# A change to a kernel

A Trainium2 kernel in raw Bass. Each change is traced through the code before it is run; then its result is given, and at the end why.

## The inputs

From the reference program:

~~~python
kernel_name = 'mk_xattn_ffn_d1_seqx_r8_15c625'
~~~

The reference program's inputs, by name, type and shape:

~~~text
x: float32 [64, 128, 128]
ctx_1024: float32 [64, 120, 128]
mask_BxS2_bf0: bool [64, 120]
L0_xattn_wq: float32 [128, 128]
L0_xattn_bq: float32 [128]
L0_xattn_wk: float32 [128, 128]
L0_xattn_bk: float32 [128]
L0_xattn_wv: float32 [128, 128]
L0_xattn_bv: float32 [128]
L0_xattn_wo: float32 [128, 128]
L0_xattn_bo: float32 [128]
L0_ffn_gate_w: float32 [128, 8]
L0_ffn_bias: float32 [8]
L0_ffn_up_w: float32 [8, 128, 512]
L0_ffn_up_b: float32 [8, 512]
L0_ffn_down_w: float32 [8, 512, 128]
L0_ffn_down_b: float32 [8, 128]
L0_ffn_sw_up: float32 [128, 512]
L0_ffn_sb_up: float32 [512]
L0_ffn_sw_down: float32 [512, 128]
L0_ffn_sb_down: float32 [128]
~~~

## The kernel

This version passes the check below. Parts that the changes do not touch are left out, as marked.

~~~python
from contextlib import ExitStack
import numpy as np
import concourse.bass as bass
from concourse import mybir
F32 = mybir.dt.float32
F32R = mybir.dt.float32r
BF16 = mybir.dt.bfloat16
U8 = mybir.dt.uint8
I32 = mybir.dt.int32
ALU = mybir.AluOpType
ACT = mybir.ActivationFunctionType
AX = mybir.AxisListType
NB, LQ, LK, D = 64, 128, 120, 128
NE, FF = 8, 512
GB = 4
NG = NB // GB
T = GB * LQ
TK = GB * LK
BIG = float(2.0 ** 100)
EPS = 1e-5
SCALE = float(1.0 / np.sqrt(8.0))
TOK = NB * LQ
NT = 2 * TOK // T + NE - 1
REGION = TOK + T
XROWS = NE * REGION + (NE - 1) * T
RW = 140
R_W, R_F, R_ID, R_PAD = 128, 136, 137, 138
WW = 2064
W_UPL, W_DNH, W_DNL, W_UPB, W_DNB, W_F, W_OH = 512, 1024, 1536, 2048, 2052, 2053, 2056
LATE_BATCH = {
# ... lines 31 to 38 left out
LATE_GROUP = {
# ... lines 40 to 43 left out
LATE_PORTION = {
# ... lines 45 to 49 left out
TILE_FROM = (14.7, 40.06, 45.42, 68.76, 94.58, 231.86, 246.49, 347.29, 351.04, 363.66, 377.84)
PORTIONS = ((0, 2), (2, 4), (4, 6), (6, 8), (8, 10), (10, 12), (12, 14), (14, 15), (15, 16))
NPOR = len(PORTIONS)
PORTION_OF = [p for p, (a, z) in enumerate(PORTIONS) for _ in range(a, z)]
PB = 4 * max(z - a for a, z in PORTIONS)
NRB = 4
EARLY = len(TILE_FROM) - 1
TILES = ([("shared", n) for n in range(EARLY)] + [("routed", r) for r in range(NT)]
# ... lines 58 to 60 left out
FINS = [ti for ti, (kind, _) in enumerate(TILES) if kind == "shared"]
FIN_FROM, FIN_STEP, FIN_STEP_LAST = 20.0, 3.6, 2.6
NX, NP, RG, NWT, NXT, NWS, NYO, NF, NFX = 5, 8, 5, 4, 3, 7, 3, 10, 15
NFS = 5
C_ID, C_TRIL, C_PRIO, C_MJ, C_SEL, C_EPS = 0, 128, 256, 264, 268, 272
C_BASE, C_TAU, C_EO, C_REG, C_TOK, C_PAD, C_N = 274, 282, 322, 331, 340, 404, 408
KB = LK // 4
HW = 9
HEAD_AT = (0, 23, 46, 96)
RANK, SCAN = 18, 5
# ... lines 71 to 86 left out
def mask_constants():
    c = np.zeros((4, 32, 4, 128), np.float32)
    key = KB * np.arange(4)[None, :, None] + np.arange(KB)[:, None, None]
    c[:, 0:KB] = np.where(key > np.arange(128), -BIG, 0.0)
    c[:, KB] = 1.0
    one = np.zeros((4, 32, 32), np.float32)
    one[:, 0:KB, 0:KB] = np.eye(KB)
    return c.reshape(128, 512), one.reshape(128, 32)
def stage_order():
    plan = []
    end = 448.0
    def us(time, stage, n, i=0):
        plan.append((time, len(plan), stage, n, i))
    def at(slot, stage, n, i=0):
        us(7.0 * slot, stage, n, i)
    for slot, stage in ((-9, "km"), (-7.1, "zeros"), (-6.4, "masks"), (-6.3, "ids"), (-3.15, "zeros2"), (-3.1, "vis"), (-3.0, "bo")):
# ... lines 103 to 173 left out
        for (stage, i), time in zip((("er", 0), ("route", 0), ("route", 1), ("rank", 0), ("place", 0), ("route", 2)), times):
# ... lines 175 to 179 left out
    def quarter(x):
        if x < 4 * EARLY:
            ti = max(int(x // 4), 0)
            return end + TILE_FROM[ti] + (x / 4 - ti) * (TILE_FROM[ti + 1] - TILE_FROM[ti])
        return end + TILE_FROM[EARLY] + 1.6 * (x - 4 * EARLY)
    for ti, (kind, n) in enumerate(TILES):
        def on(k, stage, i=0, ti=ti):
            us(quarter(4 * ti + k), stage, ti, i)
# ... lines 188 to 203 left out
            on(8.9, "send")
    done, last = [], quarter(4 * len(TILES))
    for f, ti in enumerate(FINS):
        time = done[-1] + (FIN_STEP if done[-1] < last else FIN_STEP_LAST) if f else quarter(4 * LATE0) + FIN_FROM
        time = max(time, quarter(4 * ti + 9.0))
        done.append(time)
        load = done[f - NF] + .2 if f >= NF else quarter(4 * LATE0 + 9) + .01 * f
        plan.append((done[f - NFX] + .55 if f >= NFX else quarter(4 * LATE0) - 90 + 7 * f, len(plan), "f_x", f, 0))
        plan.append((load, len(plan), "f_load", f, 0))
        plan.append((time - 2.2, len(plan), "fsum", f, 0))
        plan.append((time - .4, len(plan), "sum", f, 0))
        plan.append((time, len(plan), "fin", f, 0))
        plan.append((time + .5, len(plan), "out", f, 0))
    return [(s, n, i) for _, _, s, n, i in sorted(plan)]
EMPTIES = {"xT": ("xTs", 1), "k": ("k", 1), "q": ("q", 1), "V": ("V", 1), "A": ("max", 4), "nmT": ("nmTs", 1),
           "B": ("exp", 4), "PV": ("us", 1), "tz": ("norm", 1), "tO": ("oTs", 1), "wo": ("x1", 1), "x2T": ("x2Ts", 1), "router": ("router", 1),
           "rank": ("place", 1), "up": ("gelu", 1), "down": ("ye", 1), "t_xT": ("t_xs", 1), "yT": ("yo", 1), "sum": ("fin", 1), "bo": ("bo", 1), "vis": ("vis", 1)}
def bank_table(order):
    scores, others, table = [(i, None) for i in range(5)], [(i, None) for i in range(5, 8)], {}
    freed_by = {v: k for k, (v, _) in EMPTIES.items()}
    tiles = False
    def pool(stage):
        return scores if tiles or stage in ("A", "B") else others
    for stage, n, i in order:
        if stage == "up" and not tiles:
            tiles = True
            scores += others
        if stage in EMPTIES and not (stage == "down" and i):
            table[stage, n, i] = [pool(stage).pop(0) for _ in range(EMPTIES[stage][1])]
        if stage in freed_by:
# ... lines 234 to 239 left out
def xattn_moe_kernel(nc, x, ctxT, mask, maskT, wqT, wkT, wvT, woT, bqT, bkT, bvT, bo, gate_w, gbias,
                     up_w, down_w, wtail, sw_up, sb_upT, sw_down, sb_downT, consts, causal, unit, out):
    m_dram = nc.dram_tensor("m_scratch", (NB, LK), BF16, kind="Internal").ap()
    x1_dram = nc.dram_tensor("x1_scratch", (TOK, D), F32, kind="Internal").ap()
    xs_dram = nc.dram_tensor("xs_scratch", (XROWS, RW), F32, kind="Internal").ap()
    y_dram = nc.dram_tensor("y_scratch", (2 * TOK + NT * T, D), F32, kind="Internal").ap()
    w_dram = nc.dram_tensor("w_scratch", (NE * 128, WW), F32, kind="Internal").ap()
    order = stage_order()
    bank_of = bank_table(order)
    def fin_group(f):
        return TILES[FINS[f]][1]
    with ExitStack() as ctx:
        def sb(name, shape, dt=F32):
            return ctx.enter_context(nc.sbuf_tensor(name, shape, dt))
        def sem(name):
            return ctx.enter_context(nc.semaphore(name))
        def f(ap):
            return ap.bitcast(F32)
        banks = [ctx.enter_context(nc.psum_tensor(f"bank{i}", [128, 512], F32)) for i in range(8)]
# ... lines 259 to 336 left out
        tab = sb("tab", [1, 2 * NT + NE], I32)
        padc = sb("padc", [128, 4, RW])
        wsh = sb("wsh", [128, W_UPB], F32R)
        shb = sb("shb", [128, 8])
        stg_ = [x2t[:, 12, :], x2t[:, 13, :]]
        wrow = x2t[:, 8:12, :].rearrange("p a b -> p (a b)")
        wtmp = sb("wtmp", [128, 4, NE])
        ws_ = [sb(f"ws{i}", [128, 4]) for i in range(NWS)]
        ti_ = [sb(f"ti{i}", [128, 4], I32) for i in range(NWS)]
        second = sb("second", [128, 4])
        place = sb("place", [128, 4])
        am = sb("am", [128, 4])
        ar = sb("ar", [128, 4])
        gf_ = [sb(f"gf{i}", [128, T]) for i in range(2)]
        ye_ = [sb(f"ye{i}", [128, T]) for i in range(2)]
        xh_ = [sb(f"xh{i}", [128, T], F32R) for i in range(2)]
        xl_ = [sb(f"xl{i}", [128, T], F32R) for i in range(2)]
        gh_ = [sb(f"gh{i}", [128, T], F32R) for i in range(RG)]
        gl_ = [sb(f"gl{i}", [128, T], F32R) for i in range(3)]
        with ExitStack() as attention:
            def asb(name, shape, dt=F32):
                return attention.enter_context(nc.sbuf_tensor(name, shape, dt))
            kblk_ = [asb(f"kblk{i}", [128, GB, 4, LK]) for i in range(2)]
            qblk_ = [asb(f"qblk{i}", [128, GB, 4, LQ]) for i in range(2)]
            vm_ = [asb(f"vm{i}", [128, GB, 4, 128]) for i in range(2)]
            prob = [asb(f"prob{i}", [128, 512]) for i in range(NP)]
            x2r_ = [asb(f"x2r{i}", [128, PB, RW]) for i in range(NRB)]
            x_ = [asb(f"x{i}", [128, GB, 128]) for i in range(NX)]
            kT_ = [asb(f"kT{i}", [128, TK]) for i in range(3)]
        def room(name, floats, used):
            if floats > used:
                sb(name, [128, floats - used])
        xt_ = [sb(f"xt{i}", [128, 4, RW]) for i in range(NXT)]
        wt_ = [sb("wt0", [128, WW], F32R)]
        fx_ = [sb(f"fx{i}", [128, GB, 128]) for i in range(NFX - 7)]
        room("room_k", 2 * 16 * (LK + LQ), NXT * 4 * RW + WW + (NFX - 7) * T)
        yo_ = [sb(f"yo{i}", [128, 4, 128]) for i in range(NYO)]
        fa_ = [sb(f"fa{i}", [128, GB, 128]) for i in range(NF - 8)]
        fb_ = [sb(f"fb{i}", [128, GB, 128]) for i in range(NF - 8)]
        room("room_v", 2 * 16 * 128, (NYO + 2 * NF - 16) * T)
        fx_ += [sb(f"fx{i}", [128, GB, 128]) for i in range(NFX - 7, NFX - 4)]
        fs_ = [sb(f"fs{i}", [128, GB, 128]) for i in range(NFS)]
        room("room_p", NP * 512, (NFS + 3) * T)
        wt_ += [sb(f"wt{1 + i}", [128, WW], F32R) for i in range(2)]
        room("room_r", NRB * PB * RW, 2 * WW)
        wt_.append(sb("wt3", [128, WW], F32R))
        room("room_x", NX * T, WW)
        fa_ = [f(wt_[i // 2][:, 1024 * (i % 2):1024 * (i % 2) + T]).rearrange("p (b h) -> p b h", b=GB) for i in range(8)] + fa_
        fb_ = [f(wt_[i // 2][:, 1024 * (i % 2) + T:1024 * (i % 2) + 2 * T]).rearrange("p (b h) -> p b h", b=GB) for i in range(8)] + fb_
        fx_ += [qT_[i][:, :].rearrange("p (b h) -> p b h", b=GB) for i in range(2)]
        fx_ += [xT[:, :].rearrange("p (b h) -> p b h", b=GB), xhat]
        gl_ += [sb(f"gl{i}", [128, T], F32R) for i in range(3, RG)]
        d_con, d_cau, d_qk, d_small, d_vis, d_km8, d_km, d_sh, d_wtl, d_trash = map(
            sem, ("d_con", "d_cau", "d_qk", "d_small", "d_vis", "d_km8", "d_km", "d_sh", "d_wtl", "d_trash"))
        d_x = [sem(f"d_x{i}") for i in range(NX)]
        d_cx = [sem(f"d_cx{i}") for i in range(2)]
        d_m = [sem(f"d_m{i}") for i in range(2)]
        d_x1 = [sem(f"d_x1_{i}") for i in range(NX)]
        d_kb = [sem(f"d_kb{i}") for i in range(2)]
        d_qb = [sem(f"d_qb{i}") for i in range(2)]
        d_stg, d_wst, d_pad = map(sem, ("d_stg", "d_wst", "d_pad"))
        d_y = [sem(f"d_y{i}") for i in range(NYO)]
        d_sc = [sem(f"d_sc{i}") for i in range(NRB)]
        d_t = [sem(f"d_t{i}") for i in range(NXT)]
        d_wt = [sem(f"d_wt{i}") for i in range(NWT)]
        d_f = [sem(f"d_f{i}") for i in range(NF)]
        d_fx, d_fx2 = sem("d_fx"), sem("d_fx2")
        d_out, d_out0 = sem("d_out"), sem("d_out0")
        p_set, p_vz, p_kb, p_qb, p_rs1, p_rs2, p_xb, p_cut, p_wl, p_fs = map(
            sem, ("p_set", "p_vz", "p_kb", "p_qb", "p_rs1", "p_rs2", "p_xb", "p_cut", "p_wl", "p_fs"))
        v_set, v_msk, v_id, v_bob, v_km, v_vis, v_poi = map(sem, ("v_set", "v_msk", "v_id", "v_bob", "v_km", "v_vis", "v_poi"))
        v_st1, v_ag1, v_ve1, v_nb1, v_st2, v_ag2, v_ve2, v_nb2 = map(
            sem, ("v_st1", "v_ag1", "v_ve1", "v_nb1", "v_st2", "v_ag2", "v_ve2", "v_nb2"))
        v_mx, v_nh, v_nm, v_nT, v_rc, v_on, v_x1, v_z = map(
            sem, ("v_mx", "v_nh", "v_nm", "v_nT", "v_rc", "v_on", "v_x1", "v_z"))
        v_top, v_pos, v_idx, v_pad, v_bar, v_tab = map(sem, ("v_top", "v_pos", "v_idx", "v_pad", "v_bar", "v_tab"))
        v_xl, v_id2, v_wm, v_ws, v_lo, v_ye, v_yo, v_fin = map(
            sem, ("v_xl", "v_id2", "v_wm", "v_ws", "v_lo", "v_ye", "v_yo", "v_fin"))
        a_id, a_xh1, a_xT, a_K, a_Q, a_V, a_ex, a_U, a_oc, a_oT, a_xh2, a_x2T, a_er, a_wh, a_xh, a_ge, a_hi = map(
            sem, ("a_id", "a_xh1", "a_xT", "a_K", "a_Q", "a_V", "a_ex", "a_U", "a_oc", "a_oT", "a_xh2", "a_x2T", "a_er", "a_wh", "a_xh", "a_ge", "a_hi"))
        m_vis, m_bo, m_xT, m_K, m_Q, m_V, m_A, m_nT, m_B, m_PV, m_tz, m_tO, m_wo, m_x2T, m_rt, m_rk = map(
            sem, ("m_vis", "m_bo", "m_xT", "m_K", "m_Q", "m_V", "m_A", "m_nT", "m_B", "m_PV", "m_tz", "m_tO", "m_wo", "m_x2T", "m_rt", "m_rk"))
        m_tx, m_up, m_dn, m_yT, m_fs = map(sem, ("m_tx", "m_up", "m_dn", "m_yT", "m_fs"))
        def scattered(p):
            return 16 * sum(2 * GB * (z - a) for q, (a, z) in enumerate(PORTIONS) if q < p and q % NRB == p % NRB)
        block = ctx.enter_context(nc.Block())
        @block.sync
        def _(e):
            def load_x(n):
                e.dma_start(x_[n % NX][:, :, :], x[GB * n:GB * n + GB].rearrange("b q d -> q b d")).then_inc(d_x[n % NX], 16)
            def load_m(n):
                for g in range(4):
                    e.dma_start(mrow_[n % 2][32 * g + KB:32 * g + KB + 1, :, :, :],
                                m_dram[GB * n:GB * n + GB].rearrange("b (c k) -> b c k", c=4).unsqueeze(0)).then_inc(d_m[n % 2], 16)
            def load_ctx(n):
                e.dma_start(cx_[n % 2][:, :], ctxT[:, TK * n:TK * n + TK]).then_inc(d_cx[n % 2], 16)
# ... lines 433 to 451 left out
            def set_up():
                load_m(1)
                e.dma_start(shb[:, 0:4], sb_upT).then_inc(d_sh, 16)
                e.dma_start(shb[:, 4:5], sb_downT).then_inc(d_sh, 16)
                e.dma_start(w_dram[:, W_UPB:WW], wtail).then_inc(d_wtl, 16)
                e.wait_ge(v_set, 1)
                for r in range(NE - 1):
                    e.dma_start(xs_dram[NE * REGION + T * r:NE * REGION + T * r + T].rearrange("(p c) w -> p c w", c=4),
                                padc[:, :, :]).then_inc(d_trash, 16)
            for stage, n, i in order:
# ... lines 462 to 522 left out
                elif stage == "t_loadw":
                    r = TILES[n][1]
                    if r == 0:
                        e.wait_ge(d_wst, 16 * NE)
                        e.wait_ge(d_wtl, 16)
                        e.wait_ge(a_xh2, GB * NG)
                        for q in range(NX):
                            e.wait_ge(d_x1[q], 16 * ((NG - 1 - q) // NX + 1))
                    if r >= NWT:
                        e.wait_ge(v_ye, n - NWT + 1)
                    row = e.value_load(tab[0:1, NT + r:NT + r + 1], min_val=0, max_val=128 * (NE - 1))
                    e.dma_start(f(wt_[r % NWT][:, :]), w_dram[bass.ds(row, 128)]).then_inc(d_wt[r % NWT], 16)
                elif stage == "f_x":
                    ff, g = n, fin_group(n)
                    if ff == 0:
# ... lines 538 to 540 left out
                        for r in range(NX):
                            e.wait_ge(d_x1[r], 16 * ((NG - 1 - r) // NX + 1))
                    rows = x1_dram[T * g:T * g + T].rearrange("(b q) d -> q b d", b=GB)
                    if ff < NFX:
                        e.dma_start(fx_[ff][:, :, :], rows).then_inc(d_fx, 16)
                    else:
                        e.wait_ge(d_out0, 16 * (NG - NFX))
                        e.dma_start(fx_[ff - NFX][:, :, :], rows).then_inc(d_fx2, 16)
                elif stage == "f_load":
                    ff, g = n, fin_group(n)
                    if ff == 0:
                        for q in range(NYO):
                            e.wait_ge(d_y[q], 64 * ((NT - 1 - q) // NYO + 1))
                    if ff == 0:
                        e.wait_ge(v_ye, R0 + NT)
                    if ff >= NF:
                        e.wait_ge(p_fs, ff - NF + 1)
                    for c, dst in enumerate((fa_, fb_)):
                        e.dma_start(dst[ff % NF][:, :, :], y_dram[TOK * c + T * g:TOK * c + T * g + T]
                                    .rearrange("(b q) d -> q b d", b=GB)).then_inc(d_f[ff % NF], 16)
                elif stage == "out":
                    ff, g = n, fin_group(n)
                    e.wait_ge(v_fin, 7 * (ff + 1))
                    e.dma_start(out[GB * g:GB * g + GB].rearrange("b q d -> q b d"), fx_[ff % NFX][:, :, :]).then_inc(d_out0 if ff < NG - NFX else d_out, 16)
            e.wait_ge(d_out0, 16 * (NG - NFX))
            e.wait_ge(d_out, 16 * NFX)
        @block.scalar
        def _(e):
            e.wait_ge(d_con, 16)
            e.activation(identb[:, :], ident, ACT.Copy).then_inc(a_id, 1)
            for stage, n, i in order:
                k = 4 * n + i
                if stage == "w_split":
                    hi = wsh if n == NE else wrow.bitcast(F32R)
                    if n and n < NE:
                        e.wait_ge(d_wst, 16 * n)
                    e.wait_ge(d_stg, 32 * (n + 1))
                    e.activation(hi[:, 0:FF], stg_[0], ACT.Copy).then_inc(a_wh, 1)
                    e.activation(hi[:, W_DNH:W_DNH + FF], stg_[1], ACT.Copy).then_inc(a_wh, 1)
                elif stage == "xhat":
                    e.wait_ge(v_nb1, n + 1)
                    e.wait_ge(m_xT, n)
                    for b in range(GB):
                        e.activation(xhat[:, b, :], x_[n % NX][:, b, :], ACT.Identity, scale=rstd_[n % 2][:, b:b + 1],
                                     bias=nb_[n % 2][:, b:b + 1]).then_inc(a_xh1, 1)
                elif stage == "xTs":
                    bk = banks[bank_of["xT", n, 0][0][0]]
                    e.wait_ge(m_xT, n + 1)
                    e.wait_ge(m_Q, n)
                    e.activation(xT[:, :], bk[:, :], ACT.Copy).then_inc(a_xT, 1)
                elif stage == "k":
                    bk = banks[bank_of["k", n, 0][0][0]]
                    if n == 0:
                        e.wait_ge(d_qk, 64)
                    e.wait_ge(m_K, n + 1)
                    e.wait_ge(m_B, 16 * max(n - 2, 0))
                    e.activation(kT_[n % 3][:, :], bk[:, 0:TK], ACT.Identity, bias=bqk[:, 1:2]).then_inc(a_K, 1)
                elif stage == "q":
                    bk = banks[bank_of["q", n, 0][0][0]]
                    e.wait_ge(m_Q, n + 1)
                    e.wait_ge(m_A, 16 * max(n - 1, 0))
                    if n > 1:
                        e.wait_ge(d_qb[n % 2], 64 * (n // 2))
                    e.activation(qT_[n % 2][:, :], bk[:, :], ACT.Identity, bias=bqk[:, 0:1]).then_inc(a_Q, 1)
                elif stage == "V":
                    bk = banks[bank_of["V", n, 0][0][0]]
                    e.wait_ge(m_V, n + 1)
                    e.wait_ge(p_vz, 4)
                    e.wait_ge(m_PV, 4 * max(n - 1, 0))
                    e.activation(vm_[n % 2][0:LK, :, :, :].rearrange("p b g (j s) -> p (b g j) s", s=32)[:, :, 0:8],
                                 bk[0:LK, :].rearrange("p (h d) -> p h d", d=8), ACT.Copy).then_inc(a_V, 1)
# ... lines 612 to 626 left out
                elif stage == "exp":
                    t = GB * n + i // 2
                    for g in (2 * (i % 2), 2 * (i % 2) + 1):
# ... lines 630 to 636 left out
                        e.activation(prob[u % NP][0:LK, :], banks[bi][0:LK, :], ACT.Exp, scale=sc[0:LK, 0:1],
                                     bias=padb[0:LK, t:t + 1]).then_inc(a_ex, 1)
                elif stage == "xh2":
                    p = PORTION_OF[n]
# ... lines 641 to 644 left out
                    for b in range(GB):
                        e.activation(x2r_[p % NRB][:, a + b, 0:128], x_[n % NX][:, b, :], ACT.Identity, scale=rstd2_[n % 2][:, b:b + 1],
                                     bias=nb2_[n % 2][:, b:b + 1]).then_inc(a_xh2, 1)
                elif stage == "x2Ts":
                    bk = banks[bank_of["x2T", n, 0][0][0]]
                    e.wait_ge(m_x2T, n + 1)
                    if n == 8:
                        e.wait_ge(d_wst, 16 * NE)
                        e.wait_ge(p_wl, 2 * (NE + 1))
                    e.activation(x2t[:, n, :], bk[:, :], ACT.Copy).then_inc(a_x2T, 1)
                elif stage == "er":
                    a, z = GB * PORTIONS[n][0], GB * PORTIONS[n][1]
                    e.wait_ge(v_z, PORTIONS[n][1])
                    e.activation(er[:, a:z, :], er[:, a:z, :], ACT.Exp, scale=-1.0).then_inc(a_er, 1)
                elif stage == "t_xs":
                    if n > 1:
# ... lines 661 to 665 left out
                    else:
                        e.wait_ge(a_x2T, r + 1)
                        src = x2t[:, r, :]
                    e.activation(xh_[n % 2][:, :], src, ACT.Copy).then_inc(a_xh, 1)
                elif stage == "gelu":
                    e.wait_ge(m_up, k + 1)
                    if k == 0:
                        e.wait_ge(d_sh, 32)
                    if k >= 2:
                        e.wait_ge(v_lo, k - 1)
                    kind, r = TILES[n]
                    bias = f(wt_[r % NWT][:, W_UPB + i:W_UPB + i + 1]) if kind == "routed" else shb[:, i:i + 1]
                    e.activation(gf_[k % 2][:, :], banks[bank_of["up", n, i][0][0]][:, :], ACT.Gelu, bias=bias).then_inc(a_ge, 1)
                elif stage == "hi":
                    e.wait_ge(a_ge, k + 1)
                    if k >= RG:
                        e.wait_ge(m_dn, k - RG + 1)
                    e.activation(gh_[k % RG][:, :], gf_[k % 2][:, :], ACT.Copy).then_inc(a_hi, 1)
        @block.vector
        def _(e):
            def layer_norm_stats(n, src, stats, agg, var, s_st, s_ag, s_ve, s_rs, s_nb):
                e.wait_ge(s_nb, n)
                for b in range(GB):
                    e.bn_stats(stats[:, b, :], src[:, b, :]).then_inc(s_st, 1)
                e.wait_ge(s_st, 4 * (n + 1))
                for b in range(GB):
                    e.bn_aggr(agg[:, b, :], stats[:, b, :]).then_inc(s_ag, 1)
                e.wait_ge(s_ag, 4 * (n + 1))
                e.wait_ge(s_rs, n)
                e.tensor_scalar(var[:, :], agg[:, :, 1], EPS, None, ALU.add).then_inc(s_ve, 1)
            for stage, n, i in order:
                t = GB * n + i
                k = 4 * n + i
                if stage == "max":
                    t = GB * n + i // 2
                    for g in (2 * (i % 2), 2 * (i % 2) + 1):
# ... lines 702 to 704 left out
                        e.tensor_reduce(nm[:, g, i // 2, :], bk[:, 0:480].rearrange("p (j k) -> p j k", j=4),
                                        AX.X, ALU.max, negate=True).then_inc(v_mx, 1)
                elif stage == "km":
                    e.wait_ge(d_km8, 16)
                    e.tensor_scalar(km[:, :], km8[:, :].bitcast(U8), -BIG, None, ALU.mult).then_inc(v_km, 1)
                elif stage == "masks":
                    e.wait_ge(d_cau, 32)
# ... lines 712 to 714 left out
                elif stage == "ids":
                    e.wait_ge(d_con, 16)
                    e.tensor_copy(trilb[:, :], con[:, C_TRIL:C_TRIL + 128]).then_inc(v_id, 1)
                    e.tensor_copy(selb[:, :, :], con[:, C_SEL:C_SEL + 4].unsqueeze(2).to_broadcast([128, GB, LK])).then_inc(v_id, 1)
                    e.wait_ge(p_set, 5)
                    e.tensor_copy(padc[:, :, R_ID], con[:, C_PAD:C_PAD + 4]).then_inc(v_set, 1)
                elif stage == "vis":
                    e.wait_ge(d_vis, 16)
                    e.tensor_scalar(vis[0:LK, :], visu[0:LK, :], -1.0, 1.0, ALU.mult, ALU.add).then_inc(v_vis, 1)
                    bk = banks[bank_of["vis", 0, 0][0][0]]
                    e.wait_ge(m_vis, 1)
                    e.tensor_reduce(pt_[:, 0:1], bk[:, 64:128], AX.X, ALU.add).then_inc(v_poi, 1)
                    e.tensor_scalar(pz[:, :], bk[:, 0:64], 0.0, 3e38, ALU.is_equal, ALU.mult).then_inc(v_poi, 1)
                    e.wait_ge(v_poi, 2)
                    e.tensor_scalar(pt_[:, 1:2], pt_[:, 0:1], 0.0, None, ALU.is_gt).then_inc(v_poi, 1)
                    e.wait_ge(v_poi, 3)
                    e.tensor_scalar(pt_[:, 0:1], pt_[:, 1:2], -1.0, 1.0, ALU.mult, ALU.add).then_inc(v_poi, 1)
                    e.tensor_scalar(sc[:, :], pt_[:, 1:2], SCALE, None, ALU.mult).then_inc(v_poi, 1)
                    e.tensor_scalar(poison, pz[:, :], pt_[:, 1:2], 10.0, ALU.mult, ALU.mult).then_inc(v_poi, 1)
# ... lines 734 to 792 left out
                elif stage == "route":
                    a, z = GB * PORTIONS[n][0], GB * PORTIONS[n][1]
                    N = z - a
                    r0 = RANK * n
                    def bc(v):
                        return v[:, 0:N].unsqueeze(2).to_broadcast([128, N, NE])
                    prio = con[:, C_PRIO:C_PRIO + 8].unsqueeze(1).to_broadcast([128, N, NE])
                    S1, S2, EQ, M = s1[:, 0:N, :], s2[:, 0:N, :], eq[:, 0:N, :], Mb[:, 0:N, :]
                    def first_of(at, src, m, pm, hot):
                        e.wait_ge(v_top, r0 + at)
                        e.tensor_reduce(m[:, 0:N], src, AX.X, ALU.max).then_inc(v_top, 1)
                        e.wait_ge(v_top, r0 + at + 1)
                        e.tensor_tensor(EQ, src, bc(m), ALU.is_equal).then_inc(v_top, 1)
                        e.wait_ge(v_top, r0 + at + 2)
                        e.tensor_tensor(EQ, EQ, prio, ALU.mult).then_inc(v_top, 1)
                        e.wait_ge(v_top, r0 + at + 3)
                        e.tensor_reduce(pm[:, 0:N], EQ, AX.X, ALU.max).then_inc(v_top, 1)
                        e.wait_ge(v_top, r0 + at + 4)
                        e.tensor_tensor(oh[:, hot, 0:N, :], EQ, bc(pm), ALU.is_equal).then_inc(v_top, 1)
# ... lines 812 to 842 left out
                elif stage == "place":
                    a, z = GB * PORTIONS[n][0], GB * PORTIONS[n][1]
                    N = z - a
# ... lines 846 to 912 left out
                elif stage == "t_w":
# ... lines 914 to 917 left out
                    e.tensor_tensor(wtmp[:, :, :], xt_[r % NXT][:, :, R_W:R_W + 8],
                                    f(wt_[r % NWT][:, W_OH:W_OH + 8]).unsqueeze(1).to_broadcast([128, 4, NE]), ALU.mult).then_inc(v_wm, 1)
                    e.tensor_scalar(second[:, :], xt_[r % NXT][:, :, R_F], f(wt_[r % NWT][:, W_F:W_F + 1]), float(TOK),
                                    ALU.not_equal, ALU.mult).then_inc(v_wm, 1)
                    e.scalar_tensor_tensor(out=place[:, :], in0=xt_[r % NXT][:, :, R_PAD], scalar=float(T * r), in1=xt_[r % NXT][:, :, R_ID],
                                           op0=ALU.mult, op1=ALU.add).then_inc(v_wm, 1)
                    e.wait_ge(v_wm, 3 * (r + 1))
                    if r >= NWS:
                        e.wait_ge(v_yo, r - NWS + 1)
                        e.wait_ge(d_y[(r - NWS) % NYO], 64 * ((r - NWS) // NYO + 1))
                    e.tensor_tensor(ti_[r % NWS][:, :], place[:, :], second[:, :], ALU.add).then_inc(v_id2, 1)
                    e.tensor_reduce(ws_[r % NWS][:, :], wtmp[:, :, :], AX.X, ALU.add).then_inc(v_ws, 1)
                elif stage == "lo":
                    e.wait_ge(a_hi, k + 1)
                    if k == 3:
                        e.wait_ge(m_B, 4 * NB)
# ... lines 934 to 936 left out
                elif stage == "ye":
# ... lines 938 to 940 left out
                    if kind == "routed":
                        if r > 1:
                            e.wait_ge(m_yT, r - 1)
                        e.tensor_scalar(ye_[r % 2][:, :], bk[:, :], f(wt_[r % NWT][:, W_DNB:W_DNB + 1]), None, ALU.add).then_inc(v_ye, 1)
                    else:
                        e.tensor_scalar(x2t[:, r, :], bk[:, :], shb[:, 4:5], 0.1, ALU.add, ALU.mult).then_inc(v_ye, 1)
                elif stage == "yo":
                    r = TILES[n][1]
                    bk = banks[bank_of["yT", n, 0][0][0]][:, :].rearrange("p (c h) -> p c h", c=4)
                    e.wait_ge(m_yT, r + 1)
                    if r == 0:
                        e.wait_ge(m_PV, NB)
                    if r >= NYO:
                        e.wait_ge(d_y[r % NYO], 64 * (r // NYO))
                    e.wait_ge(v_ws, r + 1)
                    e.tensor_tensor(yo_[r % NYO][:, :, :], bk, ws_[r % NWS][:, :].unsqueeze(2).to_broadcast([128, 4, 128]), ALU.mult).then_inc(v_yo, 1)
                elif stage == "fin":
                    ff = n
                    bk = banks[bank_of["sum", n, 0][0][0]][:, :].rearrange("p (b h) -> p b h", b=GB)
                    fx = fx_[ff % NFX]
                    e.wait_ge(m_fs, ff + 1)
                    if ff < NFX:
                        e.wait_ge(d_fx, 16 * NFX)
                    else:
                        e.wait_ge(d_fx2, 16 * (NG - NFX))
                    e.wait_ge(v_fin, 7 * ff)
                    e.tensor_reduce(am[:, :], bk, AX.X, ALU.max, apply_absolute_value=True).then_inc(v_fin, 1)
                    e.wait_ge(v_fin, 7 * ff + 1)
                    e.tensor_scalar(am[:, :], am[:, :], 1e-6, None, ALU.add).then_inc(v_fin, 1)
                    e.wait_ge(v_fin, 7 * ff + 2)
                    e.reciprocal(ar[:, :], am[:, :]).then_inc(v_fin, 1)
                    e.wait_ge(v_fin, 7 * ff + 3)
                    for b in range(GB):
                        e.scalar_tensor_tensor(out=fx[:, b, :], in0=bk[:, b, :], scalar=ar[:, b:b + 1], in1=fx[:, b, :],
                                               op0=ALU.mult, op1=ALU.add).then_inc(v_fin, 1)
        @block.gpsimd
        def _(e):
            e.memset(onesb[:, :], 1.0).then_inc(p_set, 1)
            e.memset(nhalf[:, :], -0.5).then_inc(p_set, 1)
            e.memset(padc[:, :, :], 0.0).then_inc(p_set, 1)
            e.wait_ge(p_set, 3)
            e.memset(padc[:, :, R_F:R_F + 1], -1.0).then_inc(p_set, 1)
            e.memset(padc[:, :, R_PAD:R_PAD + 1], 1.0).then_inc(p_set, 1)
            e.memset(cA[:, 0:4], 0.0).then_inc(p_set, 1)
            e.memset(cB[:, 0:4], 0.0).then_inc(p_set, 1)
            e.memset(cum[:, 0:1], 0.0).then_inc(p_set, 1)
            e.memset(cum[:, NE + 1:NE + 2], 1e6).then_inc(p_set, 1)
            e.memset(kblk_[0][:, :, :, :], 0.0).then_inc(p_kb, 1)
            for stage, n, i in order:
                t = GB * n + i
                k = 4 * n + i
                if stage == "w_split":
                    row = wsh if n == NE else wrow.bitcast(F32R)
                    e.wait_ge(a_wh, 2 * n + 1)
                    e.tensor_tensor(row[:, W_UPL:W_UPL + FF], stg_[0], f(row[:, 0:FF]), ALU.subtract).then_inc(p_wl, 1)
                    e.wait_ge(a_wh, 2 * n + 2)
                    e.tensor_tensor(row[:, W_DNL:W_DNL + FF], stg_[1], f(row[:, W_DNH:W_DNH + FF]), ALU.subtract).then_inc(p_wl, 1)
                elif stage in ("zeros", "zeros2"):
                    q = int(stage == "zeros2")
# ... lines 1000 to 1002 left out
                    else:
                        e.memset(kblk_[1][:, :, :, :], 0.0).then_inc(p_kb, 1)
                    e.memset(qblk_[q][:, :, :, :], 0.0).then_inc(p_qb, 1)
                    e.memset(vm_[q][:, :, :, :], 0.0).then_inc(p_vz, 1)
                    e.wait_ge(p_vz, 2 * q + 1)
                    e.memset(vm_[q][:, :, :, :].rearrange("p b g (j s) -> p (b g j) s", s=32)[:, :, 8:9], 1.0).then_inc(p_vz, 1)
                    for q in range(NRB if q else 0):
                        e.memset(x2r_[q][:, :, R_W:RW], 0.0).then_inc(p_set, 1)
                elif stage == "rs1":
                    e.wait_ge(v_ve1, n + 1)
                    if n > 1:
                        e.wait_ge(a_xh1, 4 * (n - 1))
                    e.tensor_tensor(rstd_[n % 2][:, :], ve[:, :], nhalf[:, :], ALU.pow).then_inc(p_rs1, 1)
                elif stage == "xb":
                    e.wait_ge(a_xh1, 4 * (n + 1))
                    e.wait_ge(v_bob, 1)
                    e.tensor_tensor(x_[n % NX][:, :, :], x_[n % NX][:, :, :], bob[:, :].unsqueeze(1).to_broadcast([128, GB, 128]),
                                    ALU.add).then_inc(p_xb, 1)
                elif stage == "B":
                    for g in range(4):
                        u = 4 * t + g
                        pv = prob[u % NP][0:LK, :].rearrange("p (j q) -> p j q", j=4)
                        e.wait_ge(a_ex, u + 1)
                        e.affine_select(out=pv, in_=pv, compare_op=ALU.is_ge, fill=0.0, base=0, pattern=[[0, 4], [1, 128]],
                                        channel_multiplier=-1).then_inc(p_cut, 1)
                elif stage == "rs2":
                    e.wait_ge(v_ve2, n + 1)
                    if n > 1:
                        e.wait_ge(a_xh2, 4 * (n - 1))
                    e.tensor_tensor(rstd2_[n % 2][:, :], ve2[:, :], nhalf[:, :], ALU.pow).then_inc(p_rs2, 1)
                elif stage == "scatter":
                    rows, idx = x2r_[n % NRB], idx_[n % NRB]
                    if i == 0:
                        e.wait_ge(v_pos, SCAN * (n + 1))
                        e.wait_ge(v_top, RANK * (n + 1))
                        e.wait_ge(v_idx, 2 * (n + 1))
                        e.wait_ge(a_xh2, GB * PORTIONS[n][1])
                    for c in range(2):
                        e.indirect_dma_start(xs_dram, bass.IndirectOffsetOnAxis(ap=idx[:, c, i:i + 1], axis=0), rows[:, i, :],
                                             None).then_inc(d_sc[n % NRB], 16)
                elif stage == "send":
                    r = TILES[n][1]
                    e.wait_ge(v_yo, r + 1)
                    e.wait_ge(v_id2, r + 1)
                    for c in range(4):
                        e.indirect_dma_start(y_dram, bass.IndirectOffsetOnAxis(ap=ti_[r % NWS][:, c:c + 1], axis=0),
                                             yo_[r % NYO][:, c, :], None).then_inc(d_y[r % NYO], 16)
                elif stage == "fsum":
                    e.wait_ge(d_f[n % NF], 32 * (n // NF + 1))
                    e.wait_ge(m_fs, max(n - NFS + 1, 0))
                    e.tensor_tensor(fs_[n % NFS][:, :, :], fa_[n % NF][:, :, :], fb_[n % NF][:, :, :], ALU.add).then_inc(p_fs, 1)
        @block.tensor
        def _(e):
            def emptied(had):
                if had is None:
                    return
                stage, n, i, g = had
                t = GB * n + i
                if stage == "vis":
                    e.wait_ge(v_poi, 2)
                elif stage == "bo":
                    e.wait_ge(v_bob, 1)
                elif stage == "xT":
                    e.wait_ge(a_xT, n + 1)
                elif stage == "k":
                    e.wait_ge(a_K, n + 1)
                elif stage == "q":
                    e.wait_ge(a_Q, n + 1)
                elif stage == "V":
                    e.wait_ge(a_V, n + 1)
                elif stage == "A":
                    e.wait_ge(v_mx, 4 * t + g + 1)
                elif stage == "nmT":
                    e.wait_ge(v_nT, n + 1)
                elif stage == "B":
                    e.wait_ge(a_ex, 4 * t + g + 1)
                elif stage == "PV":
                    e.wait_ge(a_U, t + 1)
                elif stage == "tz":
                    e.wait_ge(v_on, t + 1)
                elif stage == "tO":
                    e.wait_ge(a_oT, t + 1)
                elif stage == "wo":
                    e.wait_ge(v_x1, t + 1)
                elif stage == "x2T":
                    e.wait_ge(a_x2T, n + 1)
                elif stage == "router":
                    e.wait_ge(v_z, n + 1)
                elif stage == "rank":
                    e.wait_ge(v_pos, SCAN * n + 2)
                elif stage == "up":
                    e.wait_ge(a_ge, 4 * n + i + 1)
                elif stage == "down":
                    e.wait_ge(v_ye, n + 1)
                elif stage == "t_xT":
                    e.wait_ge(v_xl, n + 1)
                elif stage == "yT":
                    e.wait_ge(v_yo, TILES[n][1] + 1)
                elif stage == "sum":
                    e.wait_ge(v_fin, 7 * (n + 1))
            def take(stage, n, i):
                (b, had), = bank_of[stage, n, i]
                emptied(had)
                return banks[b]
            e.wait_ge(d_con, 16)
            for stage, n, i in order:
                t = GB * n + i
                k = 4 * n + i
                if stage == "vis":
                    bk = take(stage, n, i)
                    e.wait_ge(v_vis, 1)
                    e.wait_ge(v_id, 1)
                    e.wait_ge(p_set, 1)
                    e.matmul(bk[:, 0:64], trilb[0:LK, :], vis[0:LK, :], start=True, stop=True)
                    e.matmul(bk[:, 64:128], onesb[0:LK, :], vis[0:LK, :], start=True, stop=True, skip_group_check=True).then_inc(m_vis, 1)
# ... lines 1118 to 1121 left out
                elif stage == "xT":
                    bk = take(stage, n, i)
                    e.wait_ge(a_xh1, 4 * (n + 1))
                    for b in range(GB):
                        ins = e.transpose(bk[:, 128 * b:128 * b + 128], xhat[:, b, :], ident)
                    ins.then_inc(m_xT, 1)
                elif stage == "k":
                    bk = take(stage, n, i)
# ... lines 1130 to 1133 left out
                elif stage == "q":
                    bk = take(stage, n, i)
                    e.wait_ge(a_xT, n + 1)
                    e.matmul(bk[:, :], wq[:, :], xT[:, :], start=True, stop=True).then_inc(m_Q, 1)
                elif stage == "V":
                    bk = take(stage, n, i)
                    e.wait_ge(d_cx[n % 2], 16 * (n // 2 + 1))
                    for b in range(GB):
                        ins = e.matmul(bk[0:LK, 128 * b:128 * b + 128], cx_[n % 2][:, LK * b:LK * b + LK], wv[:, :],
                                       start=True, stop=True, skip_group_check=True)
                    ins.then_inc(m_V, 1)
                elif stage == "A":
                    if t == 0:
# ... lines 1147 to 1224 left out
                elif stage == "rank":
                    bk = take(stage, n, i)
                    N = GB * (PORTIONS[n][1] - PORTIONS[n][0])
                    M = Mb[:, 0:N, :].rearrange("p b e -> p (b e)")
# ... lines 1229 to 1283 left out
def kernel(**inputs):
    import concourse.bacc as bacc
    from concourse.bass_utils import run_bass_kernel_spmd
    def a(name):
        return np.asarray(inputs[name])
    def c(v):
        return np.ascontiguousarray(v)
# ... lines 1291 to 1325 left out
    for name, v in arrays.items():
        feeds[f"in_{name}"] = v
        args.append(nc.dram_tensor(f"in_{name}", v.shape, mybir.dt.from_np(v.dtype), kind="ExternalInput").ap())
    args.append(nc.dram_tensor("out_0", (NB, LQ, D), F32, kind="ExternalOutput").ap())
# ... lines 1330 to 1333 left out
~~~

## The check

Each version is built for the chip and then run in the instruction-level simulator with its race detector on. The run must end, and the outputs must be finite and agree with the reference within bounds. A version can fail by a data race, a semaphore race, a deadlock, NaN or inf, wrong values, a read of memory that it has not written, or a refusal by the build. The simulator fills memory that was never written with NaN and refuses most reads of bytes that still belong to an earlier tile.

## Change 1, to the kernel above

~~~diff
--- before.py
+++ after.py
@@ -213,6 +213,8 @@
         plan.append((time - 2.2, len(plan), "fsum", f, 0))
         plan.append((time - .4, len(plan), "sum", f, 0))
         plan.append((time, len(plan), "fin", f, 0))
+        plan.append((time + .2, len(plan), "fmul", f, 0))
+        plan.append((time + .4, len(plan), "fadd", f, 0))
         plan.append((time + .5, len(plan), "out", f, 0))
     return [(s, n, i) for _, _, s, n, i in sorted(plan)]
 EMPTIES = {"xT": ("xTs", 1), "k": ("k", 1), "q": ("q", 1), "V": ("V", 1), "A": ("max", 4), "nmT": ("nmTs", 1),
@@ -346,7 +348,7 @@
         second = sb("second", [128, 4])
         place = sb("place", [128, 4])
         am = sb("am", [128, 4])
-        ar = sb("ar", [128, 4])
+        ar_ = [sb(f"ar{i}", [128, 4]) for i in range(2)]
         gf_ = [sb(f"gf{i}", [128, T]) for i in range(2)]
         ye_ = [sb(f"ye{i}", [128, T]) for i in range(2)]
         xh_ = [sb(f"xh{i}", [128, T], F32R) for i in range(2)]
@@ -402,8 +404,8 @@
         d_f = [sem(f"d_f{i}") for i in range(NF)]
         d_fx, d_fx2 = sem("d_fx"), sem("d_fx2")
         d_out, d_out0 = sem("d_out"), sem("d_out0")
-        p_set, p_vz, p_kb, p_qb, p_rs1, p_rs2, p_xb, p_cut, p_wl, p_fs = map(
-            sem, ("p_set", "p_vz", "p_kb", "p_qb", "p_rs1", "p_rs2", "p_xb", "p_cut", "p_wl", "p_fs"))
+        p_set, p_vz, p_kb, p_qb, p_rs1, p_rs2, p_xb, p_cut, p_wl, p_fs, p_fin = map(
+            sem, ("p_set", "p_vz", "p_kb", "p_qb", "p_rs1", "p_rs2", "p_xb", "p_cut", "p_wl", "p_fs", "p_fin"))
         v_set, v_msk, v_id, v_bob, v_km, v_vis, v_poi = map(sem, ("v_set", "v_msk", "v_id", "v_bob", "v_km", "v_vis", "v_poi"))
         v_st1, v_ag1, v_ve1, v_nb1, v_st2, v_ag2, v_ve2, v_nb2 = map(
             sem, ("v_st1", "v_ag1", "v_ve1", "v_nb1", "v_st2", "v_ag2", "v_ve2", "v_nb2"))
@@ -412,8 +414,8 @@
         v_top, v_pos, v_idx, v_pad, v_bar, v_tab = map(sem, ("v_top", "v_pos", "v_idx", "v_pad", "v_bar", "v_tab"))
         v_xl, v_id2, v_wm, v_ws, v_lo, v_ye, v_yo, v_fin = map(
             sem, ("v_xl", "v_id2", "v_wm", "v_ws", "v_lo", "v_ye", "v_yo", "v_fin"))
-        a_id, a_xh1, a_xT, a_K, a_Q, a_V, a_ex, a_U, a_oc, a_oT, a_xh2, a_x2T, a_er, a_wh, a_xh, a_ge, a_hi = map(
-            sem, ("a_id", "a_xh1", "a_xT", "a_K", "a_Q", "a_V", "a_ex", "a_U", "a_oc", "a_oT", "a_xh2", "a_x2T", "a_er", "a_wh", "a_xh", "a_ge", "a_hi"))
+        a_id, a_xh1, a_xT, a_K, a_Q, a_V, a_ex, a_U, a_oc, a_oT, a_xh2, a_x2T, a_er, a_wh, a_xh, a_ge, a_hi, a_fm = map(
+            sem, ("a_id", "a_xh1", "a_xT", "a_K", "a_Q", "a_V", "a_ex", "a_U", "a_oc", "a_oT", "a_xh2", "a_x2T", "a_er", "a_wh", "a_xh", "a_ge", "a_hi", "a_fm"))
         m_vis, m_bo, m_xT, m_K, m_Q, m_V, m_A, m_nT, m_B, m_PV, m_tz, m_tO, m_wo, m_x2T, m_rt, m_rk = map(
             sem, ("m_vis", "m_bo", "m_xT", "m_K", "m_Q", "m_V", "m_A", "m_nT", "m_B", "m_PV", "m_tz", "m_tO", "m_wo", "m_x2T", "m_rt", "m_rk"))
         m_tx, m_up, m_dn, m_yT, m_fs = map(sem, ("m_tx", "m_up", "m_dn", "m_yT", "m_fs"))
@@ -560,7 +562,7 @@
                                     .rearrange("(b q) d -> q b d", b=GB)).then_inc(d_f[ff % NF], 16)
                 elif stage == "out":
                     ff, g = n, fin_group(n)
-                    e.wait_ge(v_fin, 7 * (ff + 1))
+                    e.wait_ge(p_fin, ff + 1)
                     e.dma_start(out[GB * g:GB * g + GB].rearrange("b q d -> q b d"), fx_[ff % NFX][:, :, :]).then_inc(d_out0 if ff < NG - NFX else d_out, 16)
             e.wait_ge(d_out0, 16 * (NG - NFX))
             e.wait_ge(d_out, 16 * NFX)
@@ -681,6 +683,17 @@
                     if k >= RG:
                         e.wait_ge(m_dn, k - RG + 1)
                     e.activation(gh_[k % RG][:, :], gf_[k % 2][:, :], ACT.Copy).then_inc(a_hi, 1)
+                elif stage == "fmul":
+                    ff = n
+                    bk = banks[bank_of["sum", n, 0][0][0]][:, :]
+                    if ff == 0:
+                        e.wait_ge(m_yT, NT)
+                    e.wait_ge(v_fin, 3 * ff + 3)
+                    e.wait_ge(p_fin, max(ff - 1, 0))
+                    for b in range(GB):
+                        ins = e.activation(ye_[ff % 2][:, 128 * b:128 * b + 128], bk[:, 128 * b:128 * b + 128], ACT.Identity,
+                                           scale=ar_[ff % 2][:, b:b + 1])
+                    ins.then_inc(a_fm, 1)
         @block.vector
         def _(e):
             def layer_norm_stats(n, src, stats, agg, var, s_st, s_ag, s_ve, s_rs, s_nb):
@@ -957,22 +970,14 @@
                 elif stage == "fin":
                     ff = n
                     bk = banks[bank_of["sum", n, 0][0][0]][:, :].rearrange("p (b h) -> p b h", b=GB)
-                    fx = fx_[ff % NFX]
                     e.wait_ge(m_fs, ff + 1)
-                    if ff < NFX:
-                        e.wait_ge(d_fx, 16 * NFX)
-                    else:
-                        e.wait_ge(d_fx2, 16 * (NG - NFX))
-                    e.wait_ge(v_fin, 7 * ff)
+                    e.wait_ge(v_fin, 3 * ff)
                     e.tensor_reduce(am[:, :], bk, AX.X, ALU.max, apply_absolute_value=True).then_inc(v_fin, 1)
-                    e.wait_ge(v_fin, 7 * ff + 1)
+                    e.wait_ge(v_fin, 3 * ff + 1)
                     e.tensor_scalar(am[:, :], am[:, :], 1e-6, None, ALU.add).then_inc(v_fin, 1)
-                    e.wait_ge(v_fin, 7 * ff + 2)
-                    e.reciprocal(ar[:, :], am[:, :]).then_inc(v_fin, 1)
-                    e.wait_ge(v_fin, 7 * ff + 3)
-                    for b in range(GB):
-                        e.scalar_tensor_tensor(out=fx[:, b, :], in0=bk[:, b, :], scalar=ar[:, b:b + 1], in1=fx[:, b, :],
-                                               op0=ALU.mult, op1=ALU.add).then_inc(v_fin, 1)
+                    e.wait_ge(v_fin, 3 * ff + 2)
+                    e.wait_ge(a_fm, max(ff - 1, 0))
+                    e.reciprocal(ar_[ff % 2][:, :], am[:, :]).then_inc(v_fin, 1)
         @block.gpsimd
         def _(e):
             e.memset(onesb[:, :], 1.0).then_inc(p_set, 1)
@@ -1051,6 +1056,16 @@
                     e.wait_ge(d_f[n % NF], 32 * (n // NF + 1))
                     e.wait_ge(m_fs, max(n - NFS + 1, 0))
                     e.tensor_tensor(fs_[n % NFS][:, :, :], fa_[n % NF][:, :, :], fb_[n % NF][:, :, :], ALU.add).then_inc(p_fs, 1)
+                elif stage == "fadd":
+                    ff = n
+                    fx = fx_[ff % NFX]
+                    e.wait_ge(a_fm, ff + 1)
+                    if ff < NFX:
+                        e.wait_ge(d_fx, 16 * NFX)
+                    else:
+                        e.wait_ge(d_fx2, 16 * (NG - NFX))
+                    e.tensor_tensor(fx[:, :, :], ye_[ff % 2][:, :].rearrange("p (b h) -> p b h", b=GB), fx[:, :, :],
+                                    ALU.add).then_inc(p_fin, 1)
         @block.tensor
         def _(e):
             def emptied(had):
@@ -1099,7 +1114,7 @@
                 elif stage == "yT":
                     e.wait_ge(v_yo, TILES[n][1] + 1)
                 elif stage == "sum":
-                    e.wait_ge(v_fin, 7 * (n + 1))
+                    e.wait_ge(a_fm, n + 1)
             def take(stage, n, i):
                 (b, had), = bank_of[stage, n, i]
                 emptied(had)
~~~

### Trace

1. Hunks, in order.
- `stage_order`: adds `fmul` at `time + .2` and `fadd` at `time + .4`, between `fin` and `out`.
- `ar` becomes `ar_[0..1]`, each [128,4] F32, 16 bytes per partition.
- New semaphores `p_fin` and `a_fm`.
- SP `out` waits `p_fin >= ff+1` instead of `v_fin >= 7(ff+1)`.
- ACT `fmul`: reads the `sum` bank and `ar_[ff%2]`, writes `ye_[ff%2]`, increments `a_fm` once.
- DVE `fin`: three instructions instead of seven; loses the `d_fx`/`d_fx2` waits, gains an `a_fm` wait.
- Pool `fadd`: adds `ye_[ff%2]` into `fx_[ff%NFX]`, increments `p_fin`.
- PE `emptied("sum")` waits `a_fm >= n+1`.

2. Arithmetic. The old result was `fx = bk*ar + fx`, with column b of `ar`. Now ACT Identity gives `bk*ar_[:, b]` for each 128-column slice, and Pool adds it to `fx`. `ye_` is [128,512]; the rearrangement with b=4 gives [128,4,128], as `fx` has. The values are equal up to fp32 rounding.

3. Operand rules. ScalarE may read PSUM, and a [128,1] scale pointer is an ordinary ACTIVATE operand, already used in `xhat`. The bias is left at its default, as in stage `er`. `ye_` is in SBUF, so the Pool instruction touches no PSUM, which the Trainium skill's PSUM page forbids to GpSimd. Both its inputs and its output are F32 over 128 partitions.

4. `v_fin` counts. DVE makes 3 increments per fin. ff=0: waits 0, 1, 2; fmul waits 3. ff=7: waits 21, 22, 23; fmul waits 24. ff=15: waits 45, 46, 47; fmul waits 48, the final total. Does the next reduce overwrite `am` before the reciprocal reads it? `e.wait_ge(v_fin, 3 * ff)` includes the previous reciprocal, so no.

5. `ar_` reuse. Reciprocal ff=2 writes `ar_[0]`, last read by fmul 0. It waits `a_fm >= max(1,0) = 1`, which fmul 0 supplies. ff=7 waits 6, thus fmul 5 is done, the previous user of slot 1. ff=15 waits 14, fmul 13. ff=0 and 1 wait 0 on fresh slots.

6. One increment for four activations: could `a_fm` pass before slices 0 to 2 finish? The increment is on b=3. The PSUM page states that ScalarE's queue is strict FIFO, and that an engine-attached update fires on completion. Four equal-sized activations go through one pipeline in that FIFO, so b=3 completing last is the natural reading. The page does not spell out how a detector represents this, so a small residue of doubt remains; the other printed ACT loops increment on each slice.

7. `ye_` as the product buffer. Earlier users are DVE `ye` for routed tiles and PE `yT`. Shared tiles write `x2t`, not `ye_`. Before fmul 0, ACT waits `m_yT >= NT`. NT = 2*8192/512+7 = 39, and the emptied/yo tests use `m_yT >= r+1`, one per routed tile, so 39 means all `yT` reads are done, which also follow all the DVE writes. fmul 1 uses `ye_[1]` later on the same engine. This closes for both slots.
Can that wait block? `f_load 0` on SP already waits all `d_y`, hence all sends, `yo` and `yT`. Fin 0 depends on fsum 0, which needs those loads. The new wait is therefore met before fmul 0 could have had its data.

8. `ye_` reuse among fins. fmul 2 waits `p_fin >= 1`, fadd 0 done; fmul 7 waits 6, fadd 5; fmul 15 waits 14, fadd 13. Each is the last reader of that slot.

9. `fx_`. Fadd 0 to 14 wait `d_fx >= 240`: exactly 15 loads of 16 each, so all must be complete and no partial mix can meet it. Fadd 15 waits `d_fx2 >= 16`, the sole load into `fx_[0]`, itself issued after `d_out0 >= 16`, i.e. output 0 complete. Out f waits `p_fin >= f+1`, so the store sees the finished sum. Some slots alias `qT_`, `xT`, `xhat`; the loads' guards before them are partly left out, but the diff does not touch them, and fadd follows the loads.

10. The removed waits. The `d_fx` waits moved to the engine that now touches `fx`. DVE's remaining fin instructions touch the bank, `am` and `ar_` only. No later DVE instruction in the printed code reads `fx`.

11. PSUM bank. PE writes, `m_fs` lets DVE reduce, `v_fin >= 3ff+3` lets ACT read, then `a_fm` lets PE reuse. DVE's read is complete before ACT's begins, so they do not collide on bank f. DVE may reduce bank f+1 while ACT reads bank f. If both were the same bank, PE's `sum` f+1 would have waited `a_fm >= f+1`, and DVE waits `m_fs`. Other takers of the bank also go through `emptied`.

12. Deadlock: `EMPTIES` still frees the bank at `fin`, though ACT reads it 0.2 later in the plan. Could PE take it in between and wait for fmul while ACT waits in front of fmul for PE? That needs both a taker and an ACT instruction dependent on it, or on PE work queued behind it, inside a 0.2 window. Next `sum` is at least 2.6 - 0.4 = 2.2 after `fin`. Late tiles are spaced at 1.6 per quarter; their offsets and the free lines of `bank_table` are left out. A merely waiting PE is harmless unless ACT has that dependent before fmul. Such a pair in 0.2 is unlikely, not excluded.

13. Other queues. fmul f waits DVE fin f and fadd f-2; fin f waits fmul f-2; fadd f waits fmul f; out waits fadd. All point backwards in the plan. With step 2.6, fsum f+1 falls at +0.4, tied with fadd f; it waits only on loads and older `m_fs`, so either order runs. `f_load` at +0.2 waits `p_fs`, not `p_fin`. `f_x` 15 at +0.55 follows out 0 at +0.5. No cycle.

14. Semaphore sources: `a_fm` only ACT, `p_fin` only Pool, `v_fin` only DVE, all monotone. The printed semaphores number about 144, now 146. SBUF grows by 16 bytes per partition before any padding; the total cannot be formed from the printed lines.

15. Weighing. No printed access is left open. The riskiest new access is ACT's write of `ye_`, closed by `e.wait_ge(m_yT, NT)` and `e.wait_ge(p_fin, max(ff - 1, 0))`; the bank is closed by `e.wait_ge(a_fm, n + 1)`. Residual risks are the 0.2 window in the hidden schedule and the single increment per four activations. The forecast is a pass.

Verdict before the run: it passes the check (chance of passing: 87 in 100).

### Result

The version passed the check.

## Why change 1 passed

A near version failed with a data race:

~~~text
PsumBankConflict: PSUM bank conflict (core 0): Activation READ(bank7) and the earlier DVE READ(bank7) both use PSUM bank 7, partitions 0-31, and nothing orders them: the earlier instruction is DVE instruction #1642 and engine Activation is only synchronized with DVE instructions through #1641.
[cut]
~~~

From that version to this one (the hunks that bear on the fault; 5 others are left out):

~~~diff
--- before.py
+++ after.py
@@ -689,9 +686,12 @@
                 elif stage == "fmul":
                     ff = n
-                    bk = banks[bank_of["sum", n, 0][0][0]][:, :].rearrange("p (b h) -> p b h", b=GB)
-                    e.wait_ge(v_fin, 4 * ff + 3)
+                    bk = banks[bank_of["sum", n, 0][0][0]][:, :]
+                    if ff == 0:
+                        e.wait_ge(m_yT, NT)
+                    e.wait_ge(v_fin, 3 * ff + 3)
                     e.wait_ge(p_fin, max(ff - 1, 0))
-                    for b in range(1, GB):
-                        ins = e.activation(fm_[ff % 2][:, b - 1, :], bk[:, b, :], ACT.Identity, scale=ar_[ff % 2][:, b:b + 1])
+                    for b in range(GB):
+                        ins = e.activation(ye_[ff % 2][:, 128 * b:128 * b + 128], bk[:, 128 * b:128 * b + 128], ACT.Identity,
+                                           scale=ar_[ff % 2][:, b:b + 1])
                     ins.then_inc(a_fm, 1)
         @block.vector
@@ -971,20 +971,12 @@
                     ff = n
                     bk = banks[bank_of["sum", n, 0][0][0]][:, :].rearrange("p (b h) -> p b h", b=GB)
-                    fx = fx_[ff % NFX]
                     e.wait_ge(m_fs, ff + 1)
-                    if ff < NFX:
-                        e.wait_ge(d_fx, 16 * NFX)
-                    else:
-                        e.wait_ge(d_fx2, 16 * (NG - NFX))
-                    e.wait_ge(v_fin, 4 * ff)
+                    e.wait_ge(v_fin, 3 * ff)
                     e.tensor_reduce(am[:, :], bk, AX.X, ALU.max, apply_absolute_value=True).then_inc(v_fin, 1)
-                    e.wait_ge(v_fin, 4 * ff + 1)
+                    e.wait_ge(v_fin, 3 * ff + 1)
                     e.tensor_scalar(am[:, :], am[:, :], 1e-6, None, ALU.add).then_inc(v_fin, 1)
-                    e.wait_ge(v_fin, 4 * ff + 2)
+                    e.wait_ge(v_fin, 3 * ff + 2)
                     e.wait_ge(a_fm, max(ff - 1, 0))
                     e.reciprocal(ar_[ff % 2][:, :], am[:, :]).then_inc(v_fin, 1)
-                    e.wait_ge(v_fin, 4 * ff + 3)
-                    e.scalar_tensor_tensor(out=fx[:, 0, :], in0=bk[:, 0, :], scalar=ar_[ff % 2][:, 0:1], in1=fx[:, 0, :],
-                                           op0=ALU.mult, op1=ALU.add).then_inc(v_fin, 1)
         @block.gpsimd
         def _(e):
~~~

The easiest place to break was the hand-over of the `sum` bank from DVE to ACT, since both engines read it. In the near version DVE made four increments per fin. ACT started at `e.wait_ge(v_fin, 4 * ff + 3)`, which covers only reduce, add and reciprocal. The fourth DVE instruction, `scalar_tensor_tensor` with `in0=bk[:, 0, :]`, still read the bank while ACT read slices 1 to 3. The message gives bank 7, an earlier DVE read #1642, and ACT synchronized only through #1641: likely that `scalar_tensor_tensor` and the reciprocal before it. Disjoint columns do not help. The Trainium skill's PSUM page makes the unit bank × quadrant and counts read against read as a collision; the message applies the same rule.

The passing version moves all four slices to ACT and drops that DVE read. `fin` now makes three increments, so `e.wait_ge(v_fin, 3 * ff + 3)` is the complete count: 3 for the first fin, 48 for the sixteenth. The reduce, the only DVE read of the bank in `fin`, is then finished. PE reuses the bank only after `e.wait_ge(a_fm, n + 1)`. The enlarged product fits in `ye_`, which `e.wait_ge(m_yT, NT)` (39) and `e.wait_ge(p_fin, max(ff - 1, 0))` protect.

On a chip. No chip run of this version is shown, and a pass in the simulator leaves that open.

The trace in hindsight. The forecast was right. Steps 4 and 11 decided it: three increments per fin, and ACT reading only after all three. Step 7 has a false clause: "the emptied/yo tests use `m_yT >= r+1`". Only stage `yo` does; `emptied` for `yT` waits `e.wait_ge(v_yo, TILES[n][1] + 1)`. The count of 39 and the conclusion stand. Step 9 calls load 15 "the sole load into `fx_[0]`", which is false: load 0 also fills `fx_[0]`, counted in `d_fx`. Load 15 is only the sole load counted in `d_fx2`, and since it is issued after output 0 is complete, that step's conclusion stands too. Step 12 rested on left-out lines of `bank_table` and `stage_order` and on a guess about a 0.2 window; the run shows no deadlock there. The pass also settles, for the check only, step 6's doubt about one increment after four activations, and that the build accepted the space left unsummed in step 14.

To carry over. When work on a PSUM bank is split between VectorE and ScalarE, check that every access the first makes to that bank × quadrant, reads of other columns included, is ordered with the second engine's, and not merely the instruction that produces its operand.
